# A change to a kernel

A Trainium2 kernel in Tile. Each change is traced through the code before it is run; then its result is given, and at the end why.

## The reference

~~~python
import numpy as np
import jax
import jax.numpy as jnp
def _softmax(x, axis=-1):
    return jax.nn.softmax(x, axis=axis)
def _gelu(x):
    return jax.nn.gelu(x, approximate=True)
def _silu(x):
    return jax.nn.silu(x)
def _sigmoid(x):
    return jax.nn.sigmoid(x)
def _layernorm(x, axis=-1, eps=1e-05):
    m = jnp.mean(x, axis=axis, keepdims=True)
    v = jnp.var(x, axis=axis, keepdims=True)
    return (x - m) / jnp.sqrt(v + eps)
def _scatter_add(tgt, idx, src, axis=0):
    return tgt.at[idx].add(src)
def _segment_sum(src, seg, n):
    return jax.ops.segment_sum(src, seg, n)
kernel_name = 'mk_cond_resid_d1_seqx_r4_d36b50'
def setup_inputs(seed: int=0):
    np.random.seed(seed)
    _w = jnp.asarray
    def _rec_inputs():
        import jax
        import jax.numpy as jnp
        _rk = jax.random.key(seed)
        x = -0.0005207 + 1.001 * jax.random.normal(jax.random.fold_in(_rk, 1), (8, 512, 256), jnp.float32)
        _lenS = 512 - jax.random.randint(jax.random.fold_in(_rk, 7), (8,), 0, max(1, 512 // 4) + 1, jnp.int32)
        _lenS2 = 512 - jax.random.randint(jax.random.fold_in(_rk, 8), (8,), 0, max(1, 512 // 4) + 1, jnp.int32)
        fside_Bx8_0 = jax.random.uniform(jax.random.fold_in(_rk, 11), (8, 8), jnp.float32, 0.0, 0.556406)
        condB_sharedgateprob = jax.random.uniform(jax.random.fold_in(_rk, 12), (8,), jnp.float32, 0.0, 0.794948)
        return (x, fside_Bx8_0, condB_sharedgateprob)
    x, fside_Bx8_0, condB_sharedgateprob = _rec_inputs()
    def _L0_cond_setup():
        import jax, jax.numpy as jnp
        import numpy as np
        E, B, S, D, F = (8, 2, 256, 256, 1024)
        key = jax.random.key(seed)
        ks = jax.random.split(key, 9)
        sc_d = 1.0 / np.sqrt(D)
        sc_f = 1.0 / np.sqrt(F)
        hidden_states = jax.random.normal(ks[0], (B, S, D), dtype=jnp.float32)
        gating_probs = jax.nn.softmax(jax.random.normal(ks[1], (B, E), dtype=jnp.float32), axis=-1)
        shared_gate_prob = jax.nn.sigmoid(jax.random.normal(ks[2], (B, 1), dtype=jnp.float32))
        Wg = jax.random.normal(ks[3], (E, D, F), dtype=jnp.float32) * sc_d
        Wu = jax.random.normal(ks[4], (E, D, F), dtype=jnp.float32) * sc_d
        Wd = jax.random.normal(ks[5], (E, F, D), dtype=jnp.float32) * sc_f
        Sg = jax.random.normal(ks[6], (D, F), dtype=jnp.float32) * sc_d
        Su = jax.random.normal(ks[7], (D, F), dtype=jnp.float32) * sc_d
        Sd = jax.random.normal(ks[8], (F, D), dtype=jnp.float32) * sc_f
        return {'hidden_states': hidden_states, 'gating_probs': gating_probs, 'shared_gate_prob': shared_gate_prob, 'Wg': Wg, 'Wu': Wu, 'Wd': Wd, 'Sg': Sg, 'Su': Su, 'Sd': Sd}
    _L0_cond_all = _L0_cond_setup()
    _L0_cond_in = {k: v for k, v in _L0_cond_all.items() if k in ('Wg', 'Wu', 'Wd', 'Sg', 'Su', 'Sd')}
    del _L0_cond_all
    return {'x': x, 'fside_Bx8_0': fside_Bx8_0, 'condB_sharedgateprob': condB_sharedgateprob, 'L0_cond_Wg': _L0_cond_in['Wg'], 'L0_cond_Wu': _L0_cond_in['Wu'], 'L0_cond_Wd': _L0_cond_in['Wd'], 'L0_cond_Sg': _L0_cond_in['Sg'], 'L0_cond_Su': _L0_cond_in['Su'], 'L0_cond_Sd': _L0_cond_in['Sd']}
def reference(x, fside_Bx8_0, condB_sharedgateprob, L0_cond_Wg, L0_cond_Wu, L0_cond_Wd, L0_cond_Sg, L0_cond_Su, L0_cond_Sd):
    import jax
    import jax.numpy as jnp
    def _L0_cond_ref(hidden_states, gating_probs, shared_gate_prob, Wg, Wu, Wd, Sg, Su, Sd):
        import jax, jax.numpy as jnp
        import numpy as np
        E, B, S, D, F = (8, 2, 256, 256, 1024)
        h = hidden_states
        g = jnp.einsum('bsd,edf->ebsf', h, Wg)
        u = jnp.einsum('bsd,edf->ebsf', h, Wu)
        expert_outs = jnp.einsum('ebsf,efd->ebsd', jax.nn.silu(g) * u, Wd)
        expert_output = jnp.einsum('be,ebsd->bsd', gating_probs, expert_outs)
        shared = jnp.einsum('bsf,fd->bsd', jax.nn.silu(h @ Sg) * (h @ Su), Sd)
        sg = shared_gate_prob[:, :, None]
        return (1.0 - sg) * expert_output + sg * shared
    x = x + _L0_cond_ref(x, fside_Bx8_0, condB_sharedgateprob[:, None], L0_cond_Wg, L0_cond_Wu, L0_cond_Wd, L0_cond_Sg, L0_cond_Su, L0_cond_Sd)
    return x
~~~

## The kernel

This version passes the check below.

~~~python
from contextlib import ExitStack
import concourse.bass as bass
import concourse.tile as tile
from concourse import mybir
from concourse.bass import ts
from concourse.masks import make_identity
from concourse._compat import with_exitstack
F32 = mybir.dt.float32
AF = mybir.ActivationFunctionType
ALU = mybir.AluOpType
PSUM = bass.MemoryType.PSUM
@with_exitstack
def kernel_body(
    ctx: ExitStack,
    tc: tile.TileContext,
    x: bass.AP,
    gates: bass.AP,
    shared_gate: bass.AP,
    Wg: bass.AP,
    Wu: bass.AP,
    Wd: bass.AP,
    Sg: bass.AP,
    Su: bass.AP,
    Sd: bass.AP,
    out: bass.AP,
):
    nc = tc.nc
    B, S, D = x.shape
    E, _, F = Wg.shape
    P = 128
    NT = S // P
    NE = E + 1
    NI = 4
    GRP = F // (NI * P)
    NH = B // NI
    CI = (0.0, 1.0, -1.0, 2.0)
    PAIRS = ((1, 0), (0, 2), (3, 0), (1, 2), (3, 1), (3, 2))
    STARRED = 3
    OWN = (0, 1, 2, 3)
    const = ctx.enter_context(tc.tile_pool(name="const", bufs=1))
    wpool = ctx.enter_context(tc.tile_pool(name="w", bufs=5))
    atpool = ctx.enter_context(tc.tile_pool(name="at", bufs=3))
    upool = ctx.enter_context(tc.tile_pool(name="u", bufs=3))
    xpool = ctx.enter_context(tc.tile_pool(name="xp", bufs=4))
    vpool = ctx.enter_context(tc.tile_pool(name="v", bufs=3))
    bpool = ctx.enter_context(tc.tile_pool(name="b", bufs=2))
    ppool = ctx.enter_context(tc.tile_pool(name="p", bufs=6))
    ddpool = ctx.enter_context(tc.tile_pool(name="dd", bufs=8))
    hpool = ctx.enter_context(tc.tile_pool(name="h", bufs=11))
    sumpool = ctx.enter_context(tc.tile_pool(name="sum", bufs=8))
    tpool = ctx.enter_context(tc.tile_pool(name="t", bufs=2))
    apool = ctx.enter_context(tc.tile_pool(name="ap", bufs=1))
    zpool = ctx.enter_context(tc.tile_pool(name="z", bufs=6))
    spool = ctx.enter_context(tc.tile_pool(name="s", bufs=4))
    dpool = ctx.enter_context(tc.tile_pool(name="d", bufs=2))
    iopool = ctx.enter_context(tc.tile_pool(name="io", bufs=2))
    dram = ctx.enter_context(
        tc.tile_pool(name="dram", bufs=1, space=bass.MemoryType.DRAM)
    )
    ps_g = ctx.enter_context(tc.tile_pool(name="ps_g", bufs=3, space=PSUM))
    ps_o = ctx.enter_context(tc.tile_pool(name="ps_o", bufs=1, space=PSUM))
    ident = const.tile([P, P], F32, name="ident")
    make_identity(nc, ident)
    gp = nc.gpsimd
    ve = nc.vector
    paced = [False]
    def behind_in_order(ins, name):
        tc.add_manual_dep(
            ins.ins, name,
            mybir.DependencyInfo(
                mybir.DependencyClass.NoSync, mybir.DependencyReason.DATA
            ),
        )
    def transfer(to, at):
        ins = nc.sync.dma_start(to, at)
        if paced[0]:
            traced = reversed(nc.cur_bb.bb.instructions)
            product = next(i for i in traced if i.engine == mybir.EngineType.PE)
            behind_in_order(ins, product.name)
    def weights(e):
        return (Wg[e], Wu[e], Wd[e]) if e < E else (Sg, Su, Sd)
    coef = const.tile([P, NE, B], F32, name="coef")
    gt = const.tile([P, B, E], F32, name="gt")
    sgt = const.tile([P, B], F32, name="sgt")
    def load_gates():
        nc.scalar.dma_start(
            gt.rearrange("p b e -> p (b e)"),
            gates.rearrange("b e -> (b e)").partition_broadcast(P),
        )
        nc.scalar.dma_start(sgt, shared_gate.partition_broadcast(P))
    def make_coef():
        rest = const.tile([P, B], F32, name="rest")
        gp.tensor_scalar(rest, sgt, -1.0, 1.0, ALU.mult, ALU.add)
        for e in range(E):
            gp.tensor_tensor(coef[:, e, :], gt[:, :, e], rest, ALU.mult)
        gp.tensor_copy(coef[:, E, :], sgt)
    scratch = {}
    back = {}
    xhub = {}
    xdram = {}
    turned = [False, False]
    po_next = [0]
    held = [False, False]
    def new_po(name, turns=False):
        k = po_next[0]
        if held[k]:
            k = 1 - k
        if not turns:
            po_next[0] = 1 - k
        return ps_o.tile([P, S], F32, tag=f"po{k}", name=name), k
    def turn(bank, blocks):
        for t, block in enumerate(blocks):
            nc.tensor.transpose(bank[:, ts(t, P)], block, ident)
    def load_rows(pool, tag, b):
        rows = []
        for c in range(2):
            if pool is not iopool:
                t = pool.tile([P, 2, D], F32, tag=tag, name=f"xin{b}_{c}")
            elif c == 0:
                both = pool.tile([P, NT, D], F32, tag=tag, name=f"xin{b}")
            if pool is iopool:
                t = both[:, 2 * c : 2 * c + 2]
            transfer(
                t, x[b].rearrange("(p t) d -> p t d", t=NT)[:, 2 * c : 2 * c + 2, :]
            )
            rows.append(t)
        return rows
    def squares(a, b, q):
        return a[b].rearrange("s (k q d) -> q s k d", k=2, d=32)[q]
    waiting = []
    def next_square():
        if waiting:
            transfer(*waiting.pop(0))
    def all_squares():
        while waiting:
            next_square()
    def load_turned(to, b):
        at = x[b].rearrange("(c r t) d -> r t c d", r=32, t=NT)
        for k in (1, 0):
            for q in range(4):
                waiting.append((
                    to[k][ts(q, 32)].rearrange("r (t c d) -> r t c d", t=NT, d=32),
                    at[:, :, :, ts(4 * k + q, 32)],
                ))
    def first_products(u, rows):
        xt = xhub[0, 0] = xpool.tile([P, 2, S], F32, tag="x", name="x0_0")
        banks = []
        for k in range(2):
            pt, n = new_po(f"ptx0_0_{k}")
            turned[n] = True
            banks.append(pt)
        for m in range(2):
            u.bank[0, 0, m] = new_bank(u, m, "c00")
        def half(t, c):
            return t.rearrange("d (l t h) -> d l t h", l=4, h=32)[:, :, 2 * c : 2 * c + 2]
        def bring(c, k):
            at = banks[k].rearrange("d (l t h) -> d t h l", l=4, h=32)
            for t in range(2):
                nc.tensor.transpose(at[:, 2 * c + t], rows[c][:, t, ts(k, P)], ident)
            (nc.scalar.copy if k else ve.tensor_copy)(half(xt[:, k], c), half(banks[k], c))
        def product(c, m):
            nc.tensor.matmul(
                half(u.bank[0, 0, m], c), u.raw[0][:, m, 0], half(xt[:, 0], c),
                start=c == 0, stop=True, skip_group_check=True,
            )
        bring(0, 0)
        bring(0, 1)
        product(0, 0)
        bring(1, 0)
        product(0, 1)
        bring(1, 1)
        product(1, 0)
        product(1, 1)
    def turn_x(h, rows):
        for i in range(1, NI):
            xt = xpool.tile([P, 2, S], F32, tag="x", name=f"x{h}_{i}")
            for n_, k in enumerate((1, 0)):
                pt, n = new_po(f"ptx{h}_{i}_{k}")
                at = pt.rearrange("d (l t h) -> d t h l", l=4, h=32)
                for t in range(NT):
                    nc.tensor.transpose(at[:, t], rows[i][t // 2][:, t % 2, ts(k, P)], ident)
                turned[n] = True
                if k == 1:
                    nc.scalar.copy(xt[:, 1], pt)
                else:
                    ve.scalar_tensor_tensor(
                        xt[:, 0], xt[:, 1], -CI[i], pt, ALU.mult, ALU.add
                    )
                if n_ == 1:
                    xhub[h, i] = xt
                yield
    mid_block = []
    def combine():
        while mid_block:
            both, c = mid_block.pop()
            ins = ve.scalar_tensor_tensor(
                both[:, 0], both[:, 1], c, both[:, 0], ALU.mult, ALU.add
            )
            behind_in_order(ins, u.latest.ins.name)
    def prepare(h):
        def tile_of(name):
            return iopool.tile([P, 2, S], F32, tag="io", name=f"{name}{h}")
        for i in range(NI):
            to = xdram[h, i] = dram.tile([P, 2, S], F32, tag=f"xd{h}_{i}", name=f"xd{h}_{i}")
            rows = [
                zpool.tile([P, S], F32, tag="z", name=f"xin{i}_{k}_{h}") for k in range(2)
            ]
            load_turned(rows, NI * h + i)
            yield
            yield
            all_squares()
            both = tile_of(f"xt{i}_")
            for k in (1, 0):
                ve.transpose(both[:, k], rows[k])
                if k == 0 and CI[i] != 0.0:
                    mid_block.append((both, -CI[i]))
                yield
            yield
            for k in (1, 0):
                transfer(to[:, k], both[:, k])
            yield
        for p, (i, j) in enumerate(PAIRS):
            d = CI[i] - CI[j]
            to = dram.tile([P, 3, S], F32, tag=f"xs{h}_{p}", name=f"xs{h}_{p}")
            at = {}
            for n in (i, j):
                at[n] = tile_of(f"f{p}_{n}_")
                transfer(at[n], xdram[h, n])
            yield
            yield
            v, B_i, B_j = at[i][:, 0], at[i][:, 1], at[j][:, 1]
            gp.tensor_tensor(v, v, at[j][:, 0], ALU.subtract)
            yield
            for B_n in (B_j, B_i):
                if d != 1.0:
                    gp.tensor_scalar(B_n, B_n, d, 0.0, ALU.mult, ALU.add)
                gp.tensor_tensor(B_n, v, B_n, ALU.add)
                yield
            yield
            yield
            for k, made in enumerate((v, B_j, B_i)):
                transfer(to[:, k], made)
            scratch[h, p] = to
            yield
    def load_x(h, i):
        xhub[h, i] = xpool.tile([P, 2, S], F32, tag="x", name=f"x{h}_{i}")
        transfer(xhub[h, i], xdram[h, i])
    def x_difference(u, p):
        i, j = PAIRS[p]
        v = vpool.tile([P, S], F32, tag="v", name=f"v{u.name}_{p}")
        if (u.h, p) not in scratch:
            ins = ve.tensor_sub(v, xhub[u.h, i][:, 0], xhub[u.h, j][:, 0])
            if p >= 2:
                behind_in_order(ins, u.latest.ins.name)
        else:
            transfer(v, scratch[u.h, p][:, 0])
        u.V[p] = v
    def x_sums(u, p):
        i, j = PAIRS[p]
        v = u.V[p]
        b = bpool.tile([P, 2, S], F32, tag="b", name=f"b{u.name}_{p}")
        if (u.h, p) not in scratch:
            d = CI[i] - CI[j]
            B_i, B_j = xhub[u.h, i][:, 1], xhub[u.h, j][:, 1]
            if d == 1.0:
                made = [ve.tensor_add(b[:, 0], v, B_j)]
                gp.tensor_tensor(b[:, 1], v, B_i, ALU.add)
            else:
                made = [
                    ve.scalar_tensor_tensor(b[:, k], B_n, d, v, ALU.mult, ALU.add)
                    for k, B_n in enumerate((B_j, B_i))
                ]
            for ins in made if p else ():
                behind_in_order(ins, u.latest.ins.name)
            scratch[u.h, p] = dram.tile(
                [P, 3, S], F32, tag=f"xs{u.h}_{p}", name=f"xs{u.h}_{p}"
            )
            u.store.append((scratch[u.h, p], v, b))
        else:
            transfer(b, scratch[u.h, p][:, 1:3])
        u.VB[p] = b
    def store_forms(u):
        for to, v, b in u.store:
            transfer(to[:, 0], v)
            transfer(to[:, 1:3], b)
        u.store = []
    def touch_banks():
        banks = [
            pool.tile([P, S], F32, tag=tag, name=f"touch{tag}{k}")
            for pool, tag, n in ((ps_g, "g0", 3), (ps_g, "g1", 3), (ps_o, "po0", 1), (ps_o, "po1", 1))
            for k in range(n)
        ]
        zero = zpool.tile([P, 2 * S], mybir.dt.bfloat16, tag="z", name="zero")[:, :S]
        ve.memset(zero, 0.0)
        warm = const.tile([P, 1], F32, name="warm")
        nc.scalar.activation(warm, ident[:, 0:1], AF.Silu)
        for bank in banks:
            nc.tensor.matmul(bank, zero[:, 0:P], zero, start=True, stop=True)
    class Unit:
        pass
    units = []
    for h in range(NH):
        for e in range(NE):
            for g in range(GRP):
                u = Unit()
                u.n, u.h, u.e, u.g = len(units), h, e, g
                u.opens = e == 0 and g == 0
                u.closes = e == NE - 1 and g == GRP - 1
                u.name = f"{h}_{e}_{g}"
                u.raw, u.at, u.U, u.W, u.V, u.VB = {}, {}, {}, {}, {}, {}
                u.Ps, u.Ds, u.f, u.bank, u.h_ = {}, {}, {}, {}, {}
                u.sg, u.rows, u.cols, u.X, u.store = {}, {}, {}, {}, []
                u.sums = []
                u.ad, u.Ud, u.Wd, u.form = {}, {}, {}, {}
                units.append(u)
    def load_w(u, i, queue=transfer):
        if i not in u.raw:
            u.raw[i] = wpool.tile([P, 2, 2, P], F32, tag="w", name=f"w{u.name}_{i}")
        t = u.raw[i]
        known = (u.e, u.g, "at", i) in forms
        for m in range(2):
            block = weights(u.e)[m][:, ts(NI * u.g + i, P)]
            if known:
                queue(t[:, m, 0], block[0:P])
            else:
                queue(t[:, m], block.rearrange("(k p) f -> p k f", p=P))
        if known:
            queue(t[:, :, 1], forms[u.e, u.g, "at", i])
    forms = {}
    def keep_form(u, name, p, tile_):
        if u.h:
            return
        at = dram.tile(
            list(tile_.shape), F32, tag=f"f{name}{u.name}{p}", name=f"f{name}{u.name}_{p}"
        )
        forms[u.e, u.g, name, p] = at
        lag = 10 if name in ("ad", "Ud") else 4
        made.append((clock[0] + lag, at, tile_))
        made.sort(key=lambda m: m[0])
    made = []
    clock = [0]
    def store_made():
        clock[0] += 1
        while made and made[0][0] <= clock[0]:
            _, to, tile_ = made.pop(0)
            transfer(to, tile_)
    def known_form(u, name, p, tile_):
        if u.h == 0 or (u.e, u.g, name, p) not in forms:
            return False
        transfer(tile_, forms[u.e, u.g, name, p])
        return True
    def make_at(u, i):
        raw = u.raw[i]
        if CI[i] == 0.0 or u.h:
            u.at[i] = raw[:, :, 1]
            return
        t = atpool.tile([P, 2, P], F32, tag="at", name=f"at{u.name}_{i}")
        at_of(t, CI[i], raw[:, :, 0], raw[:, :, 1])
        u.at[i] = t
        keep_form(u, "at", i, t)
    def at_of(t, c, a, A):
        if c == -1.0:
            gp.tensor_tensor(t, A, a, ALU.subtract)
        else:
            gp.tensor_tensor(t, a, A, ALU.add)
            if c == 2.0:
                gp.tensor_tensor(t, t, a, ALU.add)
    def scale(U, d):
        if d != 1.0:
            gp.tensor_scalar(U, U, 1.0 / d, 0.0, ALU.mult, ALU.add)
    def w_difference(u, p):
        i, j = PAIRS[p]
        U = upool.tile([P, 2, P], F32, tag="u", name=f"u{u.name}_{p}")
        u.U[p] = U
        if not known_form(u, "U", p, U):
            gp.tensor_tensor(U, u.at[i], u.at[j], ALU.subtract)
            scale(U, CI[i] - CI[j])
            keep_form(u, "U", p, U)
    def w_sums(u, p):
        i, j = PAIRS[p]
        W = bpool.tile([P, 2, 2, P], F32, tag="wb", name=f"wb{u.name}_{p}", bufs=3)
        u.W[p] = W
        if known_form(u, "W", p, W):
            return
        gp.tensor_tensor(W[:, 0], u.U[p], u.raw[i][:, :, 0], ALU.subtract)
        gp.tensor_tensor(W[:, 1], u.raw[j][:, :, 0], u.U[p], ALU.subtract)
        keep_form(u, "W", p, W)
    def load_d(u):
        t = dpool.tile([P, NI, D], F32, tag="wd", name=f"wd{u.name}")
        r0 = NI * u.g * P
        transfer(
            t, weights(u.e)[2][r0 : r0 + NI * P].rearrange("(c p) d -> p c d", p=P)
        )
        u.raw_d = t
    def make_ad(u):
        a, A = u.raw_d[:, :, 0:P], u.raw_d[:, :, P : 2 * P]
        t = dpool.tile([P, NI - 1, P], F32, tag="ad", name=f"ad{u.name}")
        known = known_form(u, "ad", 0, t)
        for i in range(NI):
            u.ad[i] = A[:, i]
            if CI[i] != 0.0:
                u.ad[i] = t[:, i - 1]
                if not known:
                    at_of(u.ad[i], CI[i], a[:, i], A[:, i])
        if known:
            return
        keep_form(u, "ad", 0, t)
    def d_difference(u, p):
        i, j = PAIRS[p]
        lo, hi = min(i, j), max(i, j)
        made = u.form[p] = upool.tile(
            [P, 3, P], F32, tag="ud", name=f"ud{u.name}_{p}", bufs=6
        )
        u.Ud[p] = made[:, 0]
        u.Wd[p] = {lo: made[:, 1], hi: made[:, 2]}
        if known_form(u, "Ud", p, made):
            return
        gp.tensor_tensor(u.Ud[p], u.ad[i], u.ad[j], ALU.subtract)
        scale(u.Ud[p], CI[i] - CI[j])
    def d_sums(u, p):
        if u.h and (u.e, u.g, "Ud", p) in forms:
            return
        i, j = PAIRS[p]
        lo, hi = min(i, j), max(i, j)
        gp.tensor_tensor(
            u.form[p][:, 1:3],
            u.Ud[p].unsqueeze(1).to_broadcast([P, 2, P]),
            u.raw_d[:, lo : hi + 1 : hi - lo, 0:P],
            ALU.subtract,
        )
        keep_form(u, "Ud", p, u.form[p])
    def new_bank(u, m, name, spare=False):
        if spare and u.n == 0:
            turned[m] = False
            return ps_o.tile([P, S], F32, tag=f"po{m}", name=f"{name}{m}_{u.name}")
        return ps_g.tile([P, S], F32, tag=f"g{m}", name=f"{name}{m}_{u.name}")
    def finish(u, m, i, j, bank):
        if m == 0:
            s = spool.tile([P, S], F32, tag="sg", name=f"sg{i}{j}_{u.name}")
            nc.scalar.activation(s, bank, AF.Silu)
            u.sg[i, j] = s
        else:
            b = NI * u.h + j
            t = hpool.tile([P, S], F32, tag="h", name=f"h{i}{j}_{u.name}")
            u.latest = ve.scalar_tensor_tensor(
                t, u.sg[i, j], coef[:, u.e, b : b + 1], bank, ALU.mult, ALU.mult
            )
            u.h_[i, j] = t
    def P_step(u, i, m):
        if (i, i, m) not in u.bank:
            bank = u.bank[i, i, m] = new_bank(u, m, f"c{i}{i}", i == 3)
            nc.tensor.matmul(
                bank, u.raw[i][:, m, 0], xhub[u.h, i][:, 0], start=True, stop=True
            )
        bank = u.bank[i, i, m]
        if i < 3:
            t = ppool.tile([P, S], F32, tag="p", name=f"P{i}{m}_{u.name}")
            nc.scalar.copy(t, bank)
            u.Ps[i, m] = t
        for p, (k, j) in enumerate(PAIRS):
            if max(k, j) == i:
                o = u.Ps[min(k, j), m]
                t = o
                if i < 3:
                    t = zpool.tile([P, S], F32, tag="z", name=f"f{k}{j}{m}_{u.name}")
                if k == i:
                    ve.tensor_sub(t, o, bank)
                else:
                    ve.tensor_sub(t, bank, o)
                u.f[p, m] = t
    def Q_step(u, i, m):
        bank = u.bank[i, i, m]
        nc.tensor.matmul(
            bank, u.at[i][:, m], xhub[u.h, i][:, 1],
            start=False, stop=True, skip_group_check=True,
        )
        t = ddpool.tile([P, S], F32, tag="dd", name=f"D{i}{m}_{u.name}")
        u.Ds[i, m] = t
        if u.n == 0 and m == 1:
            nc.scalar.copy(t, bank)
        finish(u, m, i, i, bank)
        if u.n or m == 0:
            nc.scalar.copy(t, bank)
    def seed(u, p, ms=(0, 1)):
        i, j = PAIRS[p]
        for m in ms:
            u.bank[j, i, m] = new_bank(u, m, f"c{j}{i}")
            nc.scalar.copy(u.bank[j, i, m], u.f[p, m])
    def R1_step(u, p, m):
        i, j = PAIRS[p]
        bank = u.bank[j, i, m]
        nc.tensor.matmul(
            bank, u.U[p][:, m], u.V[p], start=False, stop=True, skip_group_check=True
        )
        other = new_bank(u, m, f"c{i}{j}")
        u.bank[i, j, m] = other
        u.latest = ve.tensor_sub(other, u.Ds[j, m], bank)
    def R_step(u, p, m, r):
        i, j = PAIRS[p] if r == 0 else PAIRS[p][::-1]
        bank = u.bank[i, j, m]
        nc.tensor.matmul(
            bank, u.W[p][:, r, m], u.VB[p][:, r],
            start=False, stop=True, skip_group_check=True,
        )
        if r == 1:
            u.latest = ve.tensor_add(bank, bank, u.Ds[j, m])
        finish(u, m, i, j, bank)
    def h_sums(u, p):
        i, j = PAIRS[p]
        if not starred(u, p):
            return
        u.X[p] = tpool.tile([P, S], F32, tag="t", name=f"X{p}_{u.name}")
        ve.tensor_sub(u.X[p], u.h_[j, i], u.h_[i, j])
        for k, l in ((i, j), (j, i)):
            for which, n in (("rows", k), ("cols", l)):
                u.sums.append((which, n, (k, l)))
    def add_sum(u):
        which, n, at = u.sums.pop(0)
        sums = getattr(u, which)
        first = n not in sums
        if first:
            sums[n] = sumpool.tile([P, S], F32, tag="sum", name=f"{which}{n}_{u.name}")
        gp.tensor_tensor(sums[n], u.h_[n, n] if first else sums[n], u.h_[at], ALU.add)
    def flush_sums(u, which, n):
        while any(w == which and k == n for w, k, _ in u.sums):
            add_sum(u)
    def starred(u, p):
        return u.n + 1 < len(units) or p < STARRED
    def closes(u, p):
        return ending(u) and starred(u, p) or u.n + 2 == len(units) and p >= STARRED
    def ending(u):
        return u.closes and u.h + 1 == NH
    kept = {}
    tied = {}
    def keep(u, acc, *keys):
        for key in keys:
            if key in acc:
                kept[key] = dram.tile(
                    [P, S], F32, tag=f"kept{key[0]}{key[1]}", name=f"kept{key[0]}{key[1]}"
                )
                transfer(kept[key], acc[key])
    def down(u, acc):
        opened = u.closes and u.h + 1 < NH
        def tile_of(key):
            acc[key] = apool.tile(
                [P, S], F32, tag=f"acc{key[0]}{key[1]}", name=f"acc{key[0]}{key[1]}_{u.h}"
            )
            return acc[key]
        def put(key, bank, s):
            if key not in acc:
                if s == 1.0:
                    nc.scalar.copy(tile_of(key), bank)
                else:
                    nc.scalar.mul(tile_of(key), bank, s)
            elif s == 1.0:
                ve.tensor_add(acc[key], bank, acc[key])
            elif s == -1.0:
                ve.tensor_sub(acc[key], acc[key], bank)
            else:
                ve.scalar_tensor_tensor(acc[key], bank, s, acc[key], ALU.mult, ALU.add)
        def seeded(key, w, b):
            po, k = new_po(f"{key[0]}{key[1]}_{u.name}")
            full = key in acc and not turned[k]
            turned[k] = False
            if full:
                nc.scalar.copy(po, acc[key])
            nc.tensor.matmul(
                po, w, b, start=not full, stop=True, skip_group_check=full
            )
            return po, full
        def carried(key, w, b):
            po, full = seeded(key, w, b)
            if full:
                nc.scalar.copy(acc[key], po)
            else:
                put(key, po, 1.0)
            return po if full else acc[key]
        def single(key, w, b):
            po, k = new_po(f"{key[0]}{key[1]}_{u.name}")
            turned[k] = False
            nc.tensor.matmul(po, w, b, start=True, stop=True)
            return po, k
        late = []
        def close_late():
            while late:
                p, i, j, d = late.pop(0)
                V = acc["V", p]
                if d == 1.0:
                    gp.tensor_tensor(acc["b", i], acc["b", i], V, ALU.add)
                    gp.tensor_tensor(acc["b", j], acc["b", j], V, ALU.subtract)
                else:
                    put(("b", i), V, 1.0)
                    put(("b", j), V, -1.0)
        def pair(p):
            i, j = PAIRS[p]
            d = CI[i] - CI[j]
            A, k = single(("r", p), u.Wd[p][i], u.h_[i, j])
            put(("B", j), A, d)
            held[k] = True
            close_late()
            yield
            args = u.Wd[p][j], u.h_[j, i]
            if p in OWN and not closes(u, p):
                carried(("S", p), *args)
            else:
                if p in OWN:
                    o, full = seeded(("S", p), *args)
                    if not full:
                        ve.tensor_add(o, o, acc["S", p])
                else:
                    o, _ = single(("s", p), *args)
                put(("B", i), o, -d)
                put(("V", p), o, -1.0)
            yield
            nc.tensor.matmul(
                A, u.Ud[p], u.X[p], start=False, stop=True, skip_group_check=True
            )
            put(("V", p), A, 1.0)
            if closes(u, p):
                late.append((p, i, j, d))
            held[k] = False
            po_next[0] = 1 - k
            if opened:
                keep(u, acc, ("V", p), ("S", p))
            yield
        if u.n == 0:
            order = (0, 1, 2, 3, 4, 5, "p0", "q0", "q1", "p1", "q2", "p2", "q3", "p3")
        elif u.n + 1 < len(units):
            order = (0, 1, 2, 3, 4, "p0", "q0", 5, "q1", "p1", "q2", "p2", "q3", "p3")
        else:
            order = (0, 1, 2, "q1", "q2", "p1", "q0", "p2", "p0", "q3", "p3")
        done = {}
        for what in order:
            if isinstance(what, int):
                yield from pair(what)
                continue
            close_late()
            i = int(what[1])
            if what[0] == "p":
                flush_sums(u, "rows", i)
                done[what] = carried(("b", i), u.raw_d[:, i, 0:P], u.rows[i])
            else:
                flush_sums(u, "cols", i)
                po, _ = single(("q", i), u.ad[i], u.cols[i])
                put(("B", i), po, 1.0)
                done[what] = po
            if opened:
                keep(u, acc, ("b" if what[0] == "p" else "B", i))
            if ending(u) and f"p{i}" in done and f"q{i}" in done:
                if CI[i] != 0.0:
                    put(("B", i), done[f"p{i}"], -CI[i])
                    tied["closing"] = nc.cur_bb.bb.instructions[-1].name
                for r in (0, 1):
                    ends[u.h, i, r] = acc["bB"[r], i]
            yield
    def load_back(h, i):
        if (h, i) not in back:
            xr = iopool.tile([P, S // 32, 2, 32], F32, tag="io", name=f"xr{h}_{i}")
            for q in range(4):
                waiting.append((xr[ts(q, 32)], squares(x, NI * h + i, q)))
            back[h, i] = xr
        return back[h, i]
    def turn_back(h, i, r):
        b = NI * h + i
        block = ends.pop((h, i, r))
        pt, n = new_po(f"pto{b}_{r}")
        turned[n] = True
        turn(pt, [block[:, ts(t, P)] for t in range(NT)])
        pt = pt.rearrange("p (t d) -> p t d", t=NT)
        for c, xr in enumerate(last_rows[i]):
            part = xr[:, :, ts(r, P)]
            ins = ve.tensor_add(part, pt[:, 2 * c : 2 * c + 2], part)
            behind_in_order(ins, tied["closing"])
    def close_rows(h):
        def pair_of(name):
            return iopool.tile([P, 2, S], F32, tag="io", name=f"{name}_{h}")
        for i in range(NI):
            y = pair_of(f"y{i}")
            for r in range(2):
                transfer(y[:, r], kept["bB"[r], i])
            yield
            for p, (k, j) in enumerate(PAIRS):
                if i not in (k, j):
                    continue
                s, d = 1.0 if i == k else -1.0, CI[k] - CI[j]
                vs = pair_of(f"vs{i}_{p}")
                transfer(vs[:, 0], kept["V", p])
                if p in OWN:
                    transfer(vs[:, 1], kept["S", p])
                yield
                yield
                if p in OWN:
                    ve.tensor_sub(vs[:, 0], vs[:, 0], vs[:, 1])
                    if i == k:
                        ve.scalar_tensor_tensor(
                            y[:, 1], vs[:, 1], -d, y[:, 1], ALU.mult, ALU.add
                        )
                    yield
                ve.scalar_tensor_tensor(y[:, 0], vs[:, 0], s, y[:, 0], ALU.mult, ALU.add)
                yield
            if CI[i] != 0.0:
                ve.scalar_tensor_tensor(
                    y[:, 1], y[:, 0], -CI[i], y[:, 1], ALU.mult, ALU.add
                )
            xr = load_back(h, i)
            yield
            yield
            all_squares()
            for r in range(2):
                t = zpool.tile([P, S], F32, tag="z", name=f"to{i}_{r}_{h}")
                ve.transpose(t, y[:, r])
                gp.tensor_tensor(
                    xr[:, :, r], t.rearrange("p (c d) -> p c d", d=32), xr[:, :, r], ALU.add
                )
                yield
            for q in range(4):
                waiting.append((squares(out, NI * h + i, q), xr[ts(q, 32)]))
            yield
            all_squares()
    last_rows = {}
    tails = {}
    def tail_banks(j, pools):
        tails[j] = [
            pool.tile([P, 2, D], F32, tag=tag, name=f"tail{j}_{c}")
            for c, (pool, tag) in enumerate(pools)
        ]
    def tail(u, i, j, first):
        for t in range(NT):
            bank = tails[j][t // 2][:, t % 2]
            nc.tensor.matmul(
                bank, u.h_[i, j][:, ts(t, P)], u.raw_d[:, i],
                start=first and t % 2 == 0, stop=True, skip_group_check=True,
            )
    def store_rows(j):
        b = NI * (NH - 1) + j
        for c, xr in enumerate(last_rows[j]):
            for t in (0, 1) if j == NI - 1 and c == 1 else (slice(0, 2),):
                if j in tails:
                    ve.tensor_add(xr[:, t], tails[j][c][:, t], xr[:, t])
                at = out[b].rearrange("(p c t) d -> p c t d", c=2, t=2)[:, c]
                transfer(at[:, t], xr[:, t])
    HUB_STEPS = [
        (what[0], int(what[1]), int(what[2]))
        for what in "Q00 Q01 P10 P11 P20 P21 Q10 Q11 Q20 Q21 P30 P31 R00 Q30 R01 Q31".split()
    ]
    FIRST_STEPS = [
        (what[0], int(what[1]), int(what[2]))
        for what in "Q00 Q01 P10 P11 P20 P21 Q10 P30 P31 Q11 Q20 Q21 R00 Q30 R01 Q31".split()
    ]
    def gate_up(u, nxt):
        def differences(p):
            if u.n:
                x_difference(u, p)
            w_difference(u, p)
        def sums(p):
            if u.n:
                x_sums(u, p)
            w_sums(u, p)
        for p, make in ((0, w_difference), (0, w_sums), (1, w_difference), (1, w_sums)):
            make(u, p)
        if u.n:
            make_at(u, 3)
        w_difference(u, 2)
        ahead = ((0, x_difference), (0, x_sums), (1, x_difference), (1, x_sums), (2, x_difference))
        if u.n:
            for p, make in ahead:
                make(u, p)
        step = 0
        for kind, i, m in HUB_STEPS if u.n else FIRST_STEPS:
            if (kind, i, m) == ("P", 3, 0) and u.n or (kind, i, m) == ("Q", 1, 0) and u.n == 0:
                seed(u, 0)
            if (kind, i, m) == ("R", 0, 0) and u.n == 0:
                seed(u, 1)
            if kind == "Q":
                Q_step(u, i, m)
            elif kind == "P":
                P_step(u, i, m)
                if u.n == 0 and m == 1 and i in (1, 3):
                    for p, make in ahead[:2] if i == 1 else ahead[2:3]:
                        make(u, p)
            else:
                R1_step(u, 0, m)
                if u.n == 0 and m == 1:
                    for p, make in ahead[3:]:
                        make(u, p)
            step += 1
            store_made()
            at = step - (3 if u.n == 1 else 0)
            if at == 2 and u.n:
                make_ad(u)
            if at in (3, 5, 7, 9, 11, 13) and u.n:
                d_difference(u, (at - 3) // 2)
            if at in (4, 6, 8, 10, 12, 14) and u.n:
                d_sums(u, (at - 4) // 2)
            yield
        if u.n == 0:
            make_ad(u)
        if u.n == 1:
            d_sums(u, 5)
        for p in range(len(PAIRS)):
            last = p + 1 == len(PAIRS)
            if p + 3 < len(PAIRS):
                differences(p + 3)
            for k in ((0, 1, 2), (3,), (4,), (), (5,), ())[p] if u.n == 0 else ():
                d_difference(u, k)
                d_sums(u, k)
            if nxt is not None:
                if 1 <= p < 5:
                    load_w(nxt, p - 1)
                if 2 <= p < 5:
                    make_at(nxt, p - 2)
            store_forms(u)
            if p == 5 and nxt is not None:
                load_d(nxt)
            if not last and u.n:
                seed(u, p + 1)
            for m in range(2):
                if not last:
                    R1_step(u, p + 1, m)
                elif nxt is not None:
                    P_step(nxt, 0, m)
                yield
                for r in range(2):
                    R_step(u, p, m, r)
                    store_made()
                    if u.n == 0 and m == 0 and r == 1:
                        if p and not last:
                            x_sums(u, p + 1)
                        if p + 3 < len(PAIRS):
                            x_difference(u, p + 3)
                    if m == 1 and r == 1:
                        h_sums(u, p)
                        if p + 2 < len(PAIRS):
                            if u.n == 0:
                                seed(u, p + 2, (0,))
                            sums(p + 2)
                            if u.n == 0:
                                seed(u, p + 2, (1,))
                    yield
    HUB = "GGD" * 8
    BLOCK = "GGDGGDGGD"
    ORDER = HUB + BLOCK * 6
    FIRST = "TGGTGGTGG" + "G" * 16 + BLOCK * 5
    LAST = (
        HUB + BLOCK * 4 + "GDGDGDGDGDGD" + "GDGDBGBXGBBGBBGBB" + "SXXXXXSSS"
    )
    ENDS = [(1, 0), (1, 1), (2, 0), (2, 1), (0, 0), (0, 1), (3, 0), (3, 1)]
    TAILS = [
        (1, 3, ((ps_g, "g0"), (ps_g, "g1"))),
        (1, 2, ((ps_g, "g0"), (ps_g, "g0"))),
        (3, 2, None),
        (2, 1, ((ps_o, "po0"), (ps_o, "po1"))),
        (3, 1, None),
        (2, 3, None),
    ]
    STORES = [0, 2, 1, 3]
    TAKE = 22
    ends = {}
    AHEAD_AT = (8, 11, 14, 17, 20)
    CLOSE_AT = (5, 8, 11, 14, 17, 20, 23)
    HAND = {mybir.EngineType.PE, mybir.EngineType.Pool}
    by_hand, first_unit = ExitStack(), ExitStack()
    by_hand.enter_context(tc.manual_schedule(engines=HAND))
    first_unit.enter_context(
        tc.manual_schedule(engines={mybir.EngineType.Activation})
    )
    load_w(units[0], 0, nc.scalar.dma_start)
    load_gates()
    touch_banks()
    loaded = []
    for i in range(NI):
        loaded.append(load_rows(hpool, "h", i))
        if i:
            load_w(units[0], i)
    turning = turn_x(0, loaded)
    first_products(units[0], loaded[0])
    for m in range(2):
        P_step(units[0], 0, m)
    load_d(units[0])
    make_coef()
    for i in range(NI):
        make_at(units[0], i)
    behind, acc, ahead, closing = iter(()), {}, prepare(1), close_rows(0)
    for u in units:
        final = u.closes
        nxt = units[u.n + 1] if u.n + 1 < len(units) else None
        g = gate_up(u, nxt)
        nG = nD = 0
        for what in FIRST if u.n == 0 else LAST if nxt is None else ORDER:
            if what == "G":
                if nG == TAKE:
                    for _ in behind:
                        pass
                    if u.opens:
                        acc = {}
                    behind = down(u, acc)
                if final and nxt is not None and nG in (18, 21, 24, 27):
                    load_x(u.h + 1, (nG - 18) // 3)
                if nxt is None and nG == 40:
                    for i in range(NI):
                        last_rows[i] = load_rows(
                            *((zpool, "z") if i < 3 else (iopool, "io")), NI * u.h + i
                        )
                if nG > TAKE and nG % 2 == 0 or nxt is None:
                    for _ in range(2 if nxt is None else 1):
                        if u.sums:
                            add_sum(u)
                for _ in range(2 if u.n and units[u.n - 1].opens else 1):
                    if nG < TAKE and u.n and units[u.n - 1].sums:
                        add_sum(units[u.n - 1])
                next(g)
                nG += 1
                next_square()
            elif what == "T":
                for _ in range(2):
                    next(turning, None)
            elif what == "B":
                turn_back(u.h, *ENDS.pop(0))
            elif what == "X":
                i, j, pools = TAILS.pop(0)
                if pools:
                    tail_banks(j, pools)
                tail(u, i, j, bool(pools))
            elif what == "S":
                store_rows(STORES.pop(0))
            else:
                next(behind, None)
                nD += 1
                if nD > 8 and nD % 3 == 1:
                    combine()
                if u.n >= 2 and nD in AHEAD_AT:
                    next(ahead, None)
                if u.h and u.n % (NE * GRP) >= 2 and nD in CLOSE_AT and nxt is not None:
                    next(closing, None)
        for _ in g:
            pass
        if u.closes:
            for _ in ahead:
                pass
        if u.n + 2 == len(units):
            for _ in closing:
                pass
            all_squares()
        if u.n == 0:
            paced[0] = True
            first_unit.close()
        for _ in turning:
            pass
    by_hand.close()
_INS = [
    "x",
    "fside_Bx8_0",
    "condB_sharedgateprob",
    "L0_cond_Wg",
    "L0_cond_Wu",
    "L0_cond_Wd",
    "L0_cond_Sg",
    "L0_cond_Su",
    "L0_cond_Sd",
]
_OUTS = [((8, 512, 256), "float32")]
def kernel(**inputs):
    import numpy as _np
    import concourse.bacc as _bacc
    import concourse.tile as _tile
    from concourse import mybir as _mybir
    from concourse.bass_utils import run_bass_kernel_spmd as _run
    nc = _bacc.Bacc("TRN2", target_bir_lowering=False, num_devices=1)
    arrays, args = {}, []
    for name in _INS:
        a = _np.ascontiguousarray(inputs[name])
        arrays[f"in_{name}_dram"] = a
        args.append(nc.dram_tensor(f"in_{name}_dram", a.shape, _mybir.dt.from_np(a.dtype), kind="ExternalInput").ap())
    for i, (shape, dtype) in enumerate(_OUTS):
        dt = _mybir.dt.from_np(_np.dtype(dtype))
        args.append(nc.dram_tensor(f"out_{i}_dram", shape, dt, kind="ExternalOutput").ap())
    with _tile.TileContext(nc) as tc:
        kernel_body(tc, *args)
    r = _run(nc, [arrays], core_ids=[0])
    got = tuple(r.results[0][f"out_{i}_dram"] for i in range(len(_OUTS)))
    return got[0]
~~~

## The check

Each version is built for the chip and then run in the instruction-level simulator with its race detector on. The run must end, and the outputs must be finite and agree with the reference within bounds. A version can fail by a data race, a semaphore race, a deadlock, NaN or inf, wrong values, a read of memory that it has not written, or a refusal by the build. The simulator fills memory that was never written with NaN and refuses most reads of bytes that still belong to an earlier tile. Tile gives a tile its slot at its first write; tiles of one tag take their slots in the order in which the code first writes them, while other ready work may be reordered; a deadlock over slots is found when the kernel is built.

## Change 1, to the kernel above

~~~diff
--- before.py
+++ after.py
@@ -643,12 +643,13 @@
                 flush_sums(u, "cols", i)
                 po, _ = single(("q", i), u.ad[i], u.cols[i])
                 put(("B", i), po, 1.0)
+                tied["column"] = nc.cur_bb.bb.instructions[-1].name
                 done[what] = po
             if opened:
                 keep(u, acc, ("b" if what[0] == "p" else "B", i))
             if ending(u) and f"p{i}" in done and f"q{i}" in done:
                 if CI[i] != 0.0:
-                    put(("B", i), done[f"p{i}"], -CI[i])
+                    put(("B", i), acc["b", i], -CI[i])
                     tied["closing"] = nc.cur_bb.bb.instructions[-1].name
                 for r in (0, 1):
                     ends[u.h, i, r] = acc["bB"[r], i]
@@ -731,6 +732,17 @@
                 bank, u.h_[i, j][:, ts(t, P)], u.raw_d[:, i],
                 start=first and t % 2 == 0, stop=True, skip_group_check=True,
             )
+    def turn_squares(h, i):
+        xr = back[h, i]
+        for r in (1, 0):
+            t = zpool.tile([P, S], F32, tag="z", name=f"to{i}_{r}_{h}")
+            behind_in_order(ve.transpose(t, ends.pop((h, i, r))), tied["column"])
+            gp.tensor_tensor(
+                xr[:, :, r], t.rearrange("p (c d) -> p c d", d=32), xr[:, :, r], ALU.add
+            )
+    def store_squares(h, i):
+        for q in range(4):
+            transfer(squares(out, NI * h + i, q), back[h, i][ts(q, 32)])
     def store_rows(j):
         b = NI * (NH - 1) + j
         for c, xr in enumerate(last_rows[j]):
@@ -842,9 +854,9 @@
     ORDER = HUB + BLOCK * 6
     FIRST = "TGGTGGTGG" + "G" * 16 + BLOCK * 5
     LAST = (
-        HUB + BLOCK * 4 + "GDGDGDGDGDGD" + "GDGDBGBXGBBGBBGBB" + "SXXXXXSSS"
+        HUB + BLOCK * 4 + "GDGDGDGDGDGD" + "GDGDVBGBXGQBBGGBB" + "XXXXXSSS"
     )
-    ENDS = [(1, 0), (1, 1), (2, 0), (2, 1), (0, 0), (0, 1), (3, 0), (3, 1)]
+    ENDS = [(1, 0), (1, 1), (2, 0), (2, 1), (3, 0), (3, 1)]
     TAILS = [
         (1, 3, ((ps_g, "g0"), (ps_g, "g1"))),
         (1, 2, ((ps_g, "g0"), (ps_g, "g0"))),
@@ -853,7 +865,7 @@
         (3, 1, None),
         (2, 3, None),
     ]
-    STORES = [0, 2, 1, 3]
+    STORES = [2, 1, 3]
     TAKE = 22
     ends = {}
     AHEAD_AT = (8, 11, 14, 17, 20)
@@ -897,7 +909,8 @@
                 if final and nxt is not None and nG in (18, 21, 24, 27):
                     load_x(u.h + 1, (nG - 18) // 3)
                 if nxt is None and nG == 40:
-                    for i in range(NI):
+                    load_back(u.h, 0)
+                    for i in range(1, NI):
                         last_rows[i] = load_rows(
                             *((zpool, "z") if i < 3 else (iopool, "io")), NI * u.h + i
                         )
@@ -921,6 +934,10 @@
                 if pools:
                     tail_banks(j, pools)
                 tail(u, i, j, bool(pools))
+            elif what == "V":
+                turn_squares(u.h, 0)
+            elif what == "Q":
+                store_squares(u.h, 0)
             elif what == "S":
                 store_rows(STORES.pop(0))
             else:
~~~

### Trace

1. The diff, in order.
   - `down`: `tied["column"]` records the instruction after the column put. The closing put for CI ≠ 0 reads `acc["b", i]` (SBUF) where it read `done["p{i}"]`.
   - `turn_squares(h, i)`: two `z` tiles [128, 512], `ve.transpose`, and a gpsimd add into `back[h, i]`.
   - `store_squares`: four DMAs from `back[h, i]` to `squares(out, ...)`.
   - `LAST`: gains V and Q, loses two B and one S. `ENDS` loses (0, 0) and (0, 1); `STORES` loses 0.
   - At nG == 40: `load_back(u.h, 0)` replaces `load_rows` for i = 0.
   - Dispatch for "V" and "Q".

2. Does the closing put read a finished value? In `carried`, when `full`, `nc.scalar.copy(acc[key], po)` fills `acc["b", i]` and the function returns `po`; otherwise it returns `acc[key]` itself. Both hold the same sum. The new operand is SBUF fp32, legal for `scalar_tensor_tensor` on the Vector engine, and Tile tracks the write of `acc["b", i]` before the read. For i = 0, `CI[0]` is 0.0 and no put occurs. Values are unchanged by this hunk.

3. Are both `ends` entries present at V? In the last unit, HUB gives 16 G and the first BLOCK six, so the new `down` starts at the G with nG == 22. The next three BLOCKs hold nine D, which are the three yields of each of pairs 0, 1 and 2. The six D after that run q1, q2, p1, q0, p2, p0. `ends[1, 0, 0]` and `ends[1, 0, 1]` are set at p0. "GDGD" then runs q3 and p3, and V follows. Both pops find their keys.

4. Does `tied["column"]` name a sensible instruction? At V it was last set by q3, whose `put(("B", 3), po, 1.0)` ends in a Vector `tensor_add`. The transposes are traced later on the same engine, so the NoSync edges point backward and form no cycle. `tied["closing"]` is likewise set by p3 before the first B.

5. Is `back[1, 0]` loaded before V? `load_back` appends four entries to `waiting`, and each G ends in `next_square()`. The G at nG == 40 issues q = 0 and nG 41 to 43 issue the rest. V comes after nG 47. All 128 partitions are written, so no unwritten bytes are read.

6. Can slots run out? `z` has six: rows for i = 1 and 2 take four, and V takes two. The `f` tiles of the last unit are read by `seed` calls, all traced before V. `io` has two: rows 3 and `xr1_0`, 4 KiB each. `closing` was exhausted at `u.n + 2 == len(units)` with `all_squares()` after it, so earlier `io` tiles have their last readers already traced. No waiting cycle appears.

7. Do the remaining letters balance? After the change the tail string holds six G, two D, six B, six X and three S. `ENDS` has six entries, `TAILS` six, `STORES` three (2, 1, 3). `last_rows[0]` no longer exists, and no remaining B or S asks for index 0. The `po0`/`po1` tail tiles come at the fourth X, after every B.

8. Which token does each column of the accumulators hold for h = 1? `squares` layout first: `xr` partition `q*32 + h`, index c, half r, d. The DRAM side runs over s in order against (partition in group, c), with 16 values of c, so s = 16·h + c.

9. In h = 0, `first_products` and `turn_x` place column (l, t, h), with l of stride 128, t of stride 32, and partition p = 4·h + l of rows where token = 4·p + t. Thus token = 16·h + 4·l + t = 16·h + c with column 32·c + h. `ve.transpose` works on 32×32 blocks (the Trainium skill says so of the Vector engine's transpose), moving column 32·c + h to partition h of its group. `close_rows(0)` therefore matches `squares`.

10. In h = 1, columns come from `prepare(1)`. `load_turned` uses `x[b].rearrange("(c r t) d -> r t c d", r=32, t=NT)`, so token = 128·c + 4·r + t, and the destination row is `"r (t c d) -> r t c d"`. After `ve.transpose`, column = 128·t + 32·c + r. Hence column 128·t + p holds token 4·p + t. The pair forms and `load_x` derive from these same tiles and keep that order.

11. The removed path agreed with it: `turn_back` transposes blocks `ts(t, P)` and adds to rows loaded as `"(p t) d -> p t d"`, and `store_rows` writes token 4·p + t.

12. Now run `turn_squares(1, 0)`. Column 32 has t = 0, c = 1, r = 0, so it is token 128. The transpose puts it at partition 0 of its group, block 1, and the add goes to `xr[.., 1, r]`, which holds x of token 0·16 + 1 = 1. `store_squares` writes the sum to out token 1. A middle one: column 256 (t = 2, c = 0, r = 0) is token 2, but lands in block 8, token 8. The last column 511 is token 511 in both maps, and column 0 is token 0. Is there some later reordering? `ends` entries are `acc` directly, and `store_squares` applies only `squares`. Nothing undoes the permutation.

13. Effect: in batch 4 (NI·1 + 0) the residual x is placed correctly, but the expert output is added to the wrong token for most rows. Those outputs are finite and differ by the size of the expert term between unrelated tokens, far beyond rounding.

14. Ordering of the new DMAs: each reads `xr` after both gpsimd adds, tracked by Tile. `out` batch 4 is written nowhere else once S for 0 is gone. No race is visible.

15. Weighing: builds, slots, loads and ordering close. The token order of h = 1 against `squares` is certain on every schedule and should show up as finite wrong values in one batch.

Verdict before the run: it gives wrong values (chance of passing: 3 in 100).

### Result

The version gave wrong values.

~~~text
output 0 (8, 512, 256): relative error 2.423e-01 (under 2e-2 is asked for); farthest at (4, 257, 170): -1.5552654266357422 for 1.8794479370117188
~~~

## Trying a fix

Step 12 found it. The message names batch 4, token 257: its residual in `xr` meets partition 16, block 1, from column 48, which holds token 128 + 64 = 192. A repair has to load and store batch 4 in `load_turned`'s order.

~~~diff
--- before.py
+++ after.py
@@ -738,10 +738,14 @@
             t = zpool.tile([P, S], F32, tag="z", name=f"to{i}_{r}_{h}")
             behind_in_order(ve.transpose(t, ends.pop((h, i, r))), tied["column"])
-            gp.tensor_tensor(
-                xr[:, :, r], t.rearrange("p (c d) -> p c d", d=32), xr[:, :, r], ALU.add
-            )
+            gp.tensor_tensor(xr[:, r], t, xr[:, r], ALU.add)
     def store_squares(h, i):
-        for q in range(4):
-            transfer(squares(out, NI * h + i, q), back[h, i][ts(q, 32)])
+        at = out[NI * h + i].rearrange("(c r t) d -> r t c d", r=32, t=NT)
+        for k in (1, 0):
+            made_rows = back[h, i][:, k]
+            for q in range(4):
+                transfer(
+                    at[:, :, :, ts(4 * k + q, 32)],
+                    made_rows[ts(q, 32)].rearrange("r (t c d) -> r t c d", t=NT, d=32),
+                )
     def store_rows(j):
         b = NI * (NH - 1) + j
@@ -910,5 +914,7 @@
                     load_x(u.h + 1, (nG - 18) // 3)
                 if nxt is None and nG == 40:
-                    load_back(u.h, 0)
+                    residual = iopool.tile([P, 2, S], F32, tag="io", name=f"xr{u.h}_0")
+                    load_turned([residual[:, k] for k in range(2)], NI * u.h)
+                    back[u.h, 0] = residual
                     for i in range(1, NI):
                         last_rows[i] = load_rows(
~~~

Load, block transpose and store now share one map: row r, block 4·t + c, token 128·c + 4·r + t, so each expert term meets its own residual. The tile keeps its 4 KiB and its tag. Eight queued loads fit exactly into nG 40 to 47, before V. The new risks are the four-dimensional store pattern, which mirrors a load that already builds, and a second fault in the V ordering; both look small. Chance of passing: 88 in 100.

The patched version passed the check.

The pass confirms that load, block transpose and store of batch 4 now agree on tokens; the patched version was not run on a chip. The patch cures the fault and keeps V, Q and the closing put, which no run tested alone. It gives up the four-transfer load and store for eight each. "A repair has to" is too strong: `load_turned` could instead read batch 4 in the order of `squares`.

## Why change 1 failed

The rule: a load's rearrange, the transposes between and the store's rearrange must compose to the identity on tokens. It comes from the code's rearranges, and the Trainium skill states that the Vector transpose works on 32×32 blocks only. Before the change, `turn_back` and `store_rows` kept these columns in the `"(p t) d"` order. A chip would store the same misplaced rows, as the addressing is in the program; not run there.

The trace in hindsight. The cause was reached: step 12 decided it, with steps 8 to 10 supplying the two column maps.

The failing run confirms step 13's placement in batch 4. It also reached a comparison of finite values, and the patched version passed with the `z` and `io` slots, the missing `last_rows[0]` and the instruction ties of steps 3 to 7 in place.

To carry over. When a change routes a result through a different store path, compose the load's rearrange, each transpose and the store's rearrange for a few columns off the ends, separately for every batch group whose columns were loaded differently. The first and last column can agree while nearly all others do not.
